# A change to a kernel

A Trainium2 kernel in raw Bass. Each change is traced through the code before it is run; then its result is given, and at the end why.

## The inputs

From the reference program:

~~~python
kernel_name = 'mk_gnn_resnorm_d1_gnn_r8_6ab0a4'
_drawn_inputs = setup_inputs
def setup_inputs(seed: int=0):
    np.random.seed(seed)
    _w = jnp.asarray
    def _rec_inputs():
        import jax
        import jax.numpy as jnp
        _gk = jax.random.key(seed)
        x = -0.0005121 + 1.001 * jax.random.normal(jax.random.fold_in(_gk, 1), (6250, 64), jnp.float32)
        src = jax.random.randint(jax.random.fold_in(_gk, 2), (200000,), 0, 6250, jnp.int32)
        dst = jax.random.randint(jax.random.fold_in(_gk, 3), (200000,), 0, 6250, jnp.int32)
        _o = jnp.argsort(dst, stable=True)
        src = src[_o]
        dst = dst[_o]
        return (x, src, dst)
    x, src, dst = _rec_inputs()
    def _L0_gnn_setup():
        import jax, jax.numpy as jnp
        import numpy as np
        N_NODES = 6250
        N_EDGES = 100000
        IN_CH = 64
        HID = 128
        OUT_CH = 64
        BN_EPS = 1e-05
        key = jax.random.key(seed)
        k = jax.random.split(key, 6)
        x = jax.random.normal(k[0], (N_NODES, IN_CH), dtype=jnp.float32)
        edge_index = jax.random.randint(k[1], (2, N_EDGES), 0, N_NODES, dtype=jnp.int64)
        gamma = jnp.ones((IN_CH,), dtype=jnp.float32)
        beta = jnp.zeros((IN_CH,), dtype=jnp.float32)
        W1 = jax.random.normal(k[2], (2 * IN_CH, HID), dtype=jnp.float32) * 0.05
        b1 = jnp.zeros((HID,), dtype=jnp.float32)
        W2 = jax.random.normal(k[3], (HID, OUT_CH), dtype=jnp.float32) * 0.05
        b2 = jnp.zeros((OUT_CH,), dtype=jnp.float32)
        return {'x': x, 'edge_index': edge_index, 'gamma': gamma, 'beta': beta, 'W1': W1, 'b1': b1, 'W2': W2, 'b2': b2}
    _L0_gnn_all = _L0_gnn_setup()
    _L0_gnn_in = {k: v for k, v in _L0_gnn_all.items() if k in ('gamma', 'beta', 'W1', 'b1', 'W2', 'b2')}
    del _L0_gnn_all
    return {'x': x, 'src': src, 'dst': dst, 'L0_gnn_gamma': _L0_gnn_in['gamma'], 'L0_gnn_beta': _L0_gnn_in['beta'], 'L0_gnn_W1': _L0_gnn_in['W1'], 'L0_gnn_b1': _L0_gnn_in['b1'], 'L0_gnn_W2': _L0_gnn_in['W2'], 'L0_gnn_b2': _L0_gnn_in['b2']}
def setup_inputs(seed=0):
    import zlib
    import numpy as np
    out = dict(_drawn_inputs(seed))
    spreads = {'L0_gnn_gamma': (1.0, 0.2),
     'L0_gnn_beta': (0.0, 0.504),
     'L0_gnn_b1': (0.0, 0.1),
     'L0_gnn_b2': (0.0, 0.1)}
    factors = {}
    for name, (base, spread) in spreads.items():
        noise = np.random.default_rng([zlib.crc32(name.encode()), seed]).standard_normal(out[name].shape)
        drawn = base * np.exp(spread * noise) if base else spread * noise
        out[name] = jnp.asarray(drawn.astype(out[name].dtype))
    for name, factor in factors.items():
        out[name] = (out[name] * factor).astype(out[name].dtype)
    return out
~~~

## The kernel

This version passes the check below. Parts that the changes do not touch are left out, as marked.

~~~python
import concourse.bass as bass
import concourse.mybir as mybir
import numpy as np
from contextlib import ExitStack
def edge_conv_program(nc, x, src, dst, gamma, beta, W1, b1, W2, b2, out):
    f32, i32, bf16 = mybir.dt.float32, mybir.dt.int32, mybir.dt.bfloat16
    ALU, ACT, AX = mybir.AluOpType, mybir.ActivationFunctionType, mybir.AxisListType
    P = 128
    N, C = x.shape
    E = src.shape[0]
    HID = W1.shape[1]
    C1 = C + 1
    TG = 4
    GE = TG * P
    WI = 2
    WE = WI * GE
    SL = 42
    NPC = 3
    SR = SL * NPC
    WB = 7
    IG = WB * WI
    ITERS = -(-E // (2 * WE * WB))
    NW = ITERS * WB
    NI = NW * WI
    S = NW * WE
    BASE = (0, E - S)
    TILES = S // P
    SB = 112
# ... lines 29 to 50 stand in the diff
    xp_dram = nc.dram_tensor("xp_dram", [N + SL, C], f32, kind="Internal").ap()
    ctx = ExitStack()
    with ctx:
        def sb(name, shape, dt=f32):
            return ctx.enter_context(nc.sbuf_tensor(name, shape, dt))
        def pb(name, shape, dt=f32):
            return ctx.enter_context(nc.psum_tensor(name, shape, dt))
        def sem(name):
            return ctx.enter_context(nc.semaphore(name))
        ident = sb("ident", [P, P])
        ones = sb("ones", [P, P])
        eps_col = sb("eps_col", [P, 1])
        part_col = sb("part_col", [P, 1])
        upper = sb("upper", [P, 1])
        slot0 = sb("slot0", [P, 1])
        slot_row = sb("slot_row", [P, SL])
        slot_rep = sb("slot_rep", [1, SR])
# ... lines 68 to 74 stand in the diff
        win_key = sb("win_key", [NW, 2])
# ... lines 76 to 87 left out
        in_order = sb("in_order", [1, 1], i32)
# ... lines 89 to 95 stand in the diff
        w_b = sb("w_b", [P, HID])
        w_ab = sb("w_ab", [C, HID])
# ... lines 98 to 100 left out
        bias1 = sb("bias1", [HID, 1])
        b2b = sb("b2b", [P, C])
# ... lines 103 to 119 stand in the diff
        norm = sb("norm", [ROWS, 5, WB])
        best = sb("best", [C1, 1 + N])
        pair_ix = sb("pair_ix", [P, 2], i32)
        pair = sb("pair", [P, 2, C])
        dst_row = sb("dst_row", [1, P], i32)
        col_row = sb("col_row", [1, P], i32)
# ... lines 126 to 136 stand in the diff
            .rearrange("p (h b e) -> p h b e", h=2, b=NB)
        last_r = hid[0:NW, :, :, :].rearrange("p a h e -> p a (h e)")
        ps_x = pb("ps_x", [P, GE])
        ps_h = pb("ps_h", [HID, 2, GE])
# ... lines 141 to 164 stand in the diff
        src_f_ready, src_ps, src_ix_ready, ix_first = sem("src_f_ready"), sem("src_ps"), sem("src_ix_ready"), sem("ix_first")
        xt_ps, xt_sb = sem("xt_ps"), sem("xt_sb")
# ... lines 167 to 171 left out
        slot_ps, slot_key_ready = sem("slot_ps"), sem("slot_key_ready")
        firsts_ready, tail_ps, tail_ready = sem("firsts_ready"), sem("tail_ps"), sem("tail_ready")
        a_ps, a_hi, a_rest, a_mid, a_lo = sem("a_ps"), sem("a_hi"), sem("a_rest"), sem("a_mid"), sem("a_lo")
        a_out = [sem(f"a_out{s}") for s in range(NS)]
# ... lines 176 to 187 stand in the diff
        rows_ps, rows_sb = sem("rows_ps"), sem("rows_sb")
        acc_ps, acc_free = sem("acc_ps"), sem("acc_free")
        end_step, end_sq, end_std, xwin_used = sem("end_step"), sem("end_sq"), sem("end_std"), sem("xwin_used")
        y_ready, y_out, tail_out = sem("y_ready"), sem("y_out"), sem("tail_out")
# ... lines 192 to 203 left out
        def edge_tiles(eng, body):
            with eng.Fori(0, E // P) as i:
                body(i, i * P)
            if E % P:
                body(E // P, E - P)
        @block.sync
# ... lines 210 to 216 stand in the diff
            sp.wait_ge(pads_ready, 2)
# ... lines 218 to 220 left out
            sp.dma_start(dst_r[0:96, 1, :], overlapped(dst, E - S - 1, 96, WE + 2, WE)).then_inc(dst_in, 16)
            sp.dma_start(dst_r[96:NW - 1, 1, :], overlapped(dst, E - S + 96 * WE - 1, NW - 97, WE + 2, WE)).then_inc(dst_in, 16)
# ... lines 223 to 229 stand in the diff
            sp.dma_start(reset_dram, reset[:, :, :].rearrange("w h e -> w (h e)")).then_inc(keys_out, 16)
# ... lines 231 to 245 left out
            def load_window(w, s):
                sp.dma_start(kb[0:SR, s, :], keys_dram[bass.ds(w, 1), :].to_broadcast([SR, 2 * WE])).then_inc(key_in[s], 16)
                for h in range(2):
                    first = sp.value_load(first_a[0:1, h, bass.ds(w, 1)], min_val=0, max_val=N)
                    sp.dma_start(aw[:, s, h, :], a_dram[bass.ds(first, SL), :, :].rearrange("n w c -> (n w) c")).then_inc(aw_in[s], 16)
# ... lines 251 to 265 stand in the diff
            def refill(b, u):
# ... lines 267 to 279 stand in the diff
                    if p + NS < WB:
                        load_window(b * WB + (p + NS), SLOT[p + NS])
                    elif p >= NS and not last:
                        load_window(b * WB + (WB + p - NS), SLOT[p - NS])
                        if p == WB - 1:
# ... lines 285 to 293 stand in the diff
                for s in range(NS):
                    sp.wait_ge(a_out[s], 32 * len(range(s, XG, NS)))
# ... lines 296 to 307 stand in the diff
                sp.wait_ge(xp_out, 48)
# ... lines 309 to 318 left out
        def _(pool):
# ... lines 320 to 329 left out
            def gather(it):
                later = not isinstance(it, int)
# ... lines 332 to 338 stand in the diff
                            pool.wait_ge(x_ps, taken)
                            pool.wait_ge(ix_in[u], copied)
# ... lines 341 to 350 left out
            with pool.If(windowed == 1):
# ... lines 352 to 364 stand in the diff
                    pool.wait_ge(ix_first, 2)
                    pool.wait_ge(g_in, loaded)
# ... lines 367 to 371 left out
        def _(act):
# ... lines 373 to 381 left out
            act.dma_start(w_a[:, :], W1[0:C, :]).then_inc(par_in, 16)
# ... lines 383 to 389 stand in the diff
            for g in range(XG):
                t0, t1 = g * TG, min(TN, g * TG + TG)
# ... lines 392 to 404 left out
            def split_mid(g):
                t0, t1 = g * TG, min(TN, g * TG + TG)
# ... lines 407 to 417 stand in the diff
            for n, (i, h) in enumerate(LAST_GROUPS):
                act.wait_ge(last_ps, n + 1)
                act.activation(last_v[:, :, :, i, h], ps_src[n % 2][:, 0:TG * NW].rearrange("p (t w) -> p t w", w=NW),
# ... lines 421 to 442 stand in the diff
                            for h in range(2):
                                act.wait_ge(hid_ps, base * 2 + (2 * k + h + 1))
# ... lines 445 to 454 stand in the diff
                    act.dma_start(pair_ix[:, 0:1], src[bass.ds(first, P)].rearrange("(p a) -> p a", a=1)).then_inc(g_in, 16)
                    act.dma_start(pair_ix[:, 1:2], dst[bass.ds(first, P)].rearrange("(p a) -> p a", a=1)).then_inc(g_in, 16)
# ... lines 457 to 472 left out
        def _(dve):
            done = [0]
            def chain(ins):
                done[0] += 1
                ins.then_inc(dve_step, 1)
                dve.wait_ge(dve_step, done[0])
            dve.memset(dst_r[0:1, 0, 0:1], -1).then_inc(pads_ready, 1)
            dve.memset(dst_r[:, 1, WE + 1:WE + 2], N).then_inc(pads_ready, 1)
# ... lines 481 to 487 stand in the diff
            first_ix = ps_src[0][:, 0:2 * SB].rearrange("p (h q) -> p q h", h=2)
# ... lines 489 to 492 left out
            dve.memset(rows[:, :, :, C:C1], 1.0).then_inc(ones_ready, 1)
# ... lines 494 to 509 stand in the diff
            dve.wait_ge(dst_in, 96)
# ... lines 511 to 544 left out
            def split_lo(g):
                n = (min(TN, g * TG + TG) - g * TG) * HID
                bank = ps_a[g % 3][0:PN, 0:n].rearrange("p (t c) -> p t c", c=HID)
# ... lines 548 to 558 stand in the diff
            dve.wait_ge(win_in, 32)
# ... lines 560 to 574 left out
            chain(dve.tensor_tensor(order[:, 3:4], order[:, 0:1], first_f[:, 0, NW:NW + 1], ALU.add))
# ... lines 576 to 617 stand in the diff
                                              ALU.is_equal).then_inc(pick_ready, 1)
                            dve.wait_ge(msg_ps, base + (j + 1))
                            if i == 0:
                                dve.wait_ge(rst_in[s], it * (32 * VISITS[s]) + 32 * (1 + SLOT[:p].count(s)))
                            if j >= 2:
                                dve.wait_ge(rows_ps, base + (j - 1))
                            if j > 0:
# ... lines 625 to 660 stand in the diff
                dve.memset(msg[C:C1, :], 1.0).then_inc(g_msg, 1)
# ... lines 662 to 696 left out
        def _(pe):
# ... lines 698 to 759 left out
            pe.matmul(ps_tail[64:ROWS, :], ones[0:1, 0:SL], first_f[:, 1, LB:NW + 1], start=True, stop=True).then_inc(tail_ps, 1)
            pe.wait_ge(weights_ready, 1)
# ... lines 762 to 780 stand in the diff
                            if j > 0:
                                pe.wait_ge(rows_sb, base + j)
# ... lines 783 to 788 stand in the diff
                            if j > 0:
                                pe.wait_ge(run_ready, base + j)
                            for h in range(2):
                                last = pe.matmul(ps_m[h * C:(h + 1) * C, :], w2[:, :], hid[:, j % 2, h, :], start=True, stop=True)
                            last.then_inc(msg_ps, 1)
                        if k < IG:
                            p, i = divmod(k, WI)
                            s = SLOT[p]
                            pe.wait_ge(onehot_ready, base + (k + 1))
# ... lines 798 to 801 left out
                            pe.wait_ge(x_sb, base + (k + 1))
# ... lines 803 to 808 stand in the diff
                            pe.wait_ge(rows_sb, base + (j + 1))
# ... lines 810 to 812 left out
                            for t in range(TG):
                                for h in range(2):
                                    last = pe.matmul(ps_acc[h * 64:h * 64 + SL, p * C1:(p + 1) * C1], pick[:, j % 2, t * 2 + h, :],
# ... lines 816 to 821 stand in the diff
                    pe.wait_ge(consts_ready, 4)
                    pe.wait_ge(g_pair_in, gathered)
                    for side in range(2):
                        last = pe.transpose(ps_x[0:C, side * P:(side + 1) * P], pair[:, side, :], ident[:, :])
# ... lines 826 to 851 left out
~~~

## The check

Each version is built for the chip and then run in the instruction-level simulator with its race detector on. The run must end, and the outputs must be finite and agree with the reference within bounds. A version can fail by a data race, a semaphore race, a deadlock, NaN or inf, wrong values, a read of memory that it has not written, or a refusal by the build. The simulator fills memory that was never written with NaN and refuses most reads of bytes that still belong to an earlier tile.

## Change 1, to the kernel above

~~~diff
--- before.py
+++ after.py
@@ -29,22 +29,29 @@
     NB = TILES // SB
     PN, TN = 125, N // 125
     XG = -(-TN // TG)
+    NOH = 10
+    EARLY, AHEAD = 6, 4
+    BT = 2 * TN
+    FILL = [(3, 0, 3, 0), (2, 2, 2, 0)] + [(2, 2, 2, 1)] * 4 + [(4, 1, 2, 1)] + [(2, 2, 2, 1)] * 6 + [(4, 1, 1, 0), (0, 1, 1, 1), (0, 1, 0, 0)]
     NS = 4
     SLOT = [p % NS for p in range(WB)]
     VISITS = [sum(SLOT[p] == s for p in range(WB)) for s in range(NS)]
     LB = NW - WB
-    HALF = IG // 2
+    SELECTED = (IG // 2 - 1, IG - 1)
+    GATHERED = [k for k in range(IG) if k not in SELECTED]
+    NG = len(GATHERED)
+    HALF = NG // 2
     ROWS = 64 + SL
     GATHERS = IG * TG * 2
-    HG = GATHERS // 2
-    GATHER_CUTS = [(0, 2), (2, 4), (4, 7)]
+    HG = HALF * TG * 2
+    GATHER_CUTS = [(0, 2), (2, 4), (4, 6)]
     SCALE = -(2.0 ** 112)
     EPS = 1e-5
     FAR = 1.0e6
     GT = -(-E // P)
     ND = 8
     assert C == 64 and HID == P and S <= E < 2 * S and TILES == NB * SB and N == PN * TN and NW <= P
-    assert E - S >= 1 and SB * TG % TG == 0 and HG // 2 * 2 <= SB * 2
+    assert E - S >= 1 and HG <= SB * 2 and sum(sum(f) for f in FILL) == BT and BT % NOH == 0
     keys_dram = nc.dram_tensor("keys_dram", [NW, 2 * WE], bf16, kind="Internal").ap()
     reset_dram = nc.dram_tensor("reset_dram", [NW, 2 * WE], bf16, kind="Internal").ap()
     a_dram = nc.dram_tensor("a_dram", [N + SL, NPC, HID], bf16, kind="Internal").ap()
@@ -68,7 +75,7 @@
         slot_key = sb("slot_key", [P, 1])
         zeros = sb("zeros", [P, NPC * HID], bf16)
         zeros_f = sb("zeros_f", [P, C])
-        src_t = sb("src_t", [P, 2, NB, P], i32)
+        src_t = sb("src_t", [P, 2 * NB * P], i32)
         src_ix = sb("src_ix", [P, NB, SB, 2], i32)
         ix = [sb(f"ix{u}", [P, HG], i32) for u in range(2)]
         dst_r = sb("dst_r", [NW, 2, WE + 2], i32)
@@ -89,7 +96,8 @@
         tail_ix = sb("tail_ix", [P, WB], i32)
         tail_f = sb("tail_f", [P, WB])
         tail_far = sb("tail_far", [P, WB])
-        xn = sb("xn", [P, TN, C])
+        xtab = sb("xtab", [P, NPC, TN, C], bf16)
+        late = sb("late", [P, 4 * GE + 2 * TG * 2 * SL + GE])
         part = sb("part", [P, C])
         part_sq = sb("part_sq", [P, C])
         w_a = sb("w_a", [C, HID])
@@ -103,17 +111,16 @@
         gam = sb("gam", [P, 1])
         bet = sb("bet", [P, 1])
         bn = sb("bn", [P, 6])
-        a_st = sb("a_st", [P, NS, TG, NPC, HID], bf16)
-        xs = sb("xs", [P, IG, TG, 2, C])
+        oh = sb("oh", [P, NOH, 2 * GE], bf16)
+        node0 = sb("node0", [P, 1])
+        minus_key = sb("minus_key", [P, 1])
+        xs = sb("xs", [P, NG, TG, 2, C])
         kb = sb("kb", [P, NS, 2 * WE], bf16)
         rb = sb("rb", [P, NS, WE], bf16)
         aw = sb("aw", [SR, NS, 2, HID], bf16)
-        xg = sb("xg", [P, 2, GE])
-        onehot = sb("onehot", [SR, 2, 2, GE], bf16)
         hid = sb("hid", [HID, 2, 2, GE])
         runmax = sb("runmax", [P, 2, GE])
         rows = sb("rows", [P, 2, TG * 2, C1])
-        pick = sb("pick", [P, 2, TG * 2, SL])
         xwin = sb("xwin", [ROWS, WB, C])
         bias2 = sb("bias2", [ROWS, WB, C])
         y = sb("y", [ROWS, WB, C])
@@ -126,11 +133,19 @@
         msg = sb("msg", [C1, P])
         acc = sb("acc", [P, C1])
         xblk = sb("xblk", [P, C])
-        res = sb("res", [P, C])
-        cen = sb("cen", [P, C])
         cen_sq = sb("cen_sq", [P, C])
         nrm = sb("nrm", [P, 5])
         yblk = sb("yblk", [P, C])
+        src_tv = src_t[:, :].rearrange("p (h b e) -> p h b e", h=2, b=NB)
+        src_b = src_t[0:PN, 0:2 * GE]
+        xn = late[:, 0:TN * C].rearrange("p (t c) -> p t c", c=C)
+        xg = late[:, 0:2 * GE].rearrange("p (u e) -> p u e", u=2)
+        onehot = late[0:SR, 2 * GE:4 * GE].bitcast(bf16).rearrange("p (u h e) -> p u h e", u=2, h=2)
+        pick = late[:, 4 * GE:4 * GE + 2 * TG * 2 * SL].rearrange("p (u n s) -> p u n s", u=2, s=SL)
+        node_key = late[0:PN, 4 * GE + 2 * TG * 2 * SL:].bitcast(bf16)
+        a_st = oh[:, :, :].rearrange("p n e -> p (n e)")[:, 0:NS * TG * NPC * HID]\
+            .rearrange("p (s t w c) -> p s t w c", s=NS, t=TG, w=NPC)
+        res, cen = part[:, :], part_sq[:, :]
         xt = best[0:C, 0:N]
         xc = kb[:, :, :].rearrange("p s e -> p (s e)").bitcast(f32)[0:PN, 0:TN * C].rearrange("p (t c) -> p t c", c=C)
         src_f = rb[:, :, :].rearrange("p s e -> p (s e)").bitcast(f32)[0:SB, 0:2 * NB * P]\
@@ -141,24 +156,26 @@
         ps_m = pb("ps_m", [P, GE])
         ps_rows = pb("ps_rows", [P, GE])
         ps_acc = pb("ps_acc", [P, GE])
-        ps_c = pb("ps_c", [P, GE])
-        ps_s = pb("ps_s", [P, GE])
+        ps_g = pb("ps_g", [P, GE])
+        ps_k = pb("ps_k", [P, GE])
         acc_v = ps_acc[0:ROWS, 0:WB * C1].rearrange("p (w c) -> p w c", c=C1)
-        one_v = ps_c[0:SR, 0:1].rearrange("p (a b) -> p a b", a=1).to_broadcast([SR, 2, GE])
-        slots_v = ps_c[:, 1:1 + SL].rearrange("p (a n) -> p a n", a=1).to_broadcast([P, TG * 2, SL])
+        slots_ps = ps_acc[:, WB * C1:WB * C1 + SL]
+        slots_v = slots_ps.rearrange("p (a n) -> p a n", a=1).to_broadcast([P, TG * 2, SL])
         ps_xt = [ps_x, ps_rows]
         ps_a = [ps_x, ps_m, ps_rows]
         ps_order = ps_acc[0:1, 0:1]
-        ps_sum = ps_s[:, 0:C]
-        ps_var = ps_s[:, 0:2]
-        ps_bias = ps_s[:, 0:1]
+        node_keys_ps = ps_k[0:PN, :].bitcast(bf16)
+        ps_sum = ps_g[:, 0:C]
+        ps_var = ps_g[:, 0:2]
+        ps_bias = ps_g[:, 0:1]
         ps_slot = ps_m[0:SR, 0:1]
         ps_tail = ps_m[0:ROWS, 0:WB + 1]
         ps_src = [ps_h[:, 0, :], ps_h[:, 1, :]]
         SRC_GROUPS = [(1, 3), (3, 5), (5, NB)]
         LAST_GROUPS = [(i, h) for i in range(WI) for h in range(2)]
         consts_ready, ones_ready, zeros_ready = sem("consts_ready"), sem("ones_ready"), sem("zeros_ready")
-        psum_consts = sem("psum_consts")
+        slots_ready, cols_ready = sem("slots_ready"), sem("cols_ready")
+        x_hi, x_rest, x_mid, x_lo = sem("x_hi"), sem("x_rest"), sem("x_mid"), sem("x_lo")
         src_first, src_in, dst_in, x_in = sem("src_first"), sem("src_in"), sem("dst_in"), sem("x_in")
         win_in, par_in = sem("win_in"), sem("par_in")
         pads_ready = sem("pads_ready")
@@ -176,12 +193,14 @@
         keys_out, xp_out = sem("keys_out"), sem("xp_out")
         dve_step = sem("dve_step")
         ix_in = [sem(f"ix_in{u}") for u in range(2)]
-        rows_in = [sem(f"rows_in{k}") for k in range(IG)]
+        rows_in = [sem(f"rows_in{k}") for k in range(NG)]
         key_in = [sem(f"key_in{s}") for s in range(NS)]
         rst_in = [sem(f"rst_in{s}") for s in range(NS)]
         aw_in = [sem(f"aw_in{s}") for s in range(NS)]
         xwin_in = sem("xwin_in")
-        onehot_ready, pick_ready = sem("onehot_ready"), sem("pick_ready")
+        src_b_in, node_key_ready, node_ps = sem("src_b_in"), sem("node_key_ready"), sem("node_ps")
+        oh_ready, oh_used = sem("oh_ready"), sem("oh_used")
+        distance, onehot_ready, pick_ready = sem("distance"), sem("onehot_ready"), sem("pick_ready")
         x_ps, x_sb = sem("x_ps"), sem("x_sb")
         hid_ps, hid_sb = sem("hid_ps"), sem("hid_sb")
         msg_ps, run_ready = sem("msg_ps"), sem("run_ready")
@@ -210,7 +229,7 @@
         def _(sp):
             for h in range(2):
                 tiles = src[BASE[h]:BASE[h] + S].rearrange("(b q e) -> q b e", q=SB, e=P)
-                sp.dma_start(src_t[0:SB, h, 0, :], tiles[:, 0, :]).then_inc(src_first, 16)
+                sp.dma_start(src_tv[0:SB, h, 0, :], tiles[:, 0, :]).then_inc(src_first, 16)
             nodes = x.rearrange("(p t) c -> p t c", t=TN)
             sp.dma_start(xn[0:112, :, :], nodes[0:112, :, :]).then_inc(x_in, 16)
             sp.dma_start(xn[112:PN, :, :], nodes[112:PN, :, :]).then_inc(x_in, 16)
@@ -223,7 +242,7 @@
             sp.dma_start(dst_r[NW - 1:NW, 1, 0:WE + 1], overlapped(dst, E - WE - 1, 1, WE + 1, WE)).then_inc(dst_in, 16)
             for h in range(2):
                 tiles = src[BASE[h]:BASE[h] + S].rearrange("(b q e) -> q b e", q=SB, e=P)
-                sp.dma_start(src_t[0:SB, h, 1:NB, :], tiles[:, 1:NB, :]).then_inc(src_in, 16)
+                sp.dma_start(src_tv[0:SB, h, 1:NB, :], tiles[:, 1:NB, :]).then_inc(src_in, 16)
             sp.wait_ge(keys_ready, 2)
             sp.dma_start(keys_dram, keys[:, :, :].rearrange("w h e -> w (h e)")).then_inc(keys_out, 16)
             sp.wait_ge(reset_ready, 1)
@@ -251,15 +270,22 @@
                 for h in range(2):
                     sp.dma_start(rb[h * C:(h + 1) * C, s, :],
                                  reset_dram[bass.ds(w, 1), h * WE:(h + 1) * WE].to_broadcast([C, WE])).then_inc(rst_in[s], 16)
+            def load_src(b, u, used):
+                if used is not None:
+                    sp.wait_ge(node_key_ready, used)
+                for h in range(2):
+                    edges = src[bass.ds(b * (IG * GE) + ((u * (IG // 2) + IG // 2 - 1) * GE + BASE[h]), GE)]
+                    sp.dma_start(src_b[:, h * GE:(h + 1) * GE],
+                                 edges.rearrange("(a e) -> a e", a=1).to_broadcast([PN, GE])).then_inc(src_b_in, 16)
             def load_nodes(b):
                 for p in range(WB):
                     for h in range(2):
                         first = sp.value_load(first_o[0:1, h, bass.ds(b * WB + p, 1)], min_val=0, max_val=N)
                         sp.dma_start(xwin[h * 64:h * 64 + SL, p, :], xp_dram[bass.ds(first, SL), :]).then_inc(xwin_in, 16)
             def store_nodes(b):
-                sp.wait_ge(y_ready, b + 1)
+                sp.wait_ge(y_ready, b + 2)
                 for p in range(WB):
-                    sp.wait_ge(y_out, b * (WB * 32) + (p * 32 + 16))
+                    sp.wait_ge(y_out, b * (WB * 32) + (p * 32 + WB * 32 + 16))
                     for h in range(2):
                         first = sp.value_load(first_o[0:1, h, bass.ds(b * WB + p, 1)], min_val=0, max_val=N - SL)
                         sp.dma_start(out[bass.ds(first, SL), :], y[h * 64:h * 64 + SL, p, :]).then_inc(y_out, 16)
@@ -267,13 +293,14 @@
                 for k in range(u * HALF, (u + 1) * HALF):
                     sp.wait_ge(rows_in[k], b * (TG * 32) + TG * 32)
                 ix_cols = src_ix[:, :, :, :].rearrange("p b q h -> p (b q h)")
-                sp.dma_start(ix[u][:, :], ix_cols[:, bass.ds(b * GATHERS + (GATHERS + u * HG), HG)]).then_inc(ix_in[u], 16)
+                sp.dma_start(ix[u][:, :], ix_cols[:, bass.ds(b * GATHERS + (GATHERS + u * (GATHERS // 2)), HG)]).then_inc(ix_in[u], 16)
             def body(b, first, last):
                 if first:
                     refill(b, 0)
-                else:
-                    sp.wait_ge(xwin_used, b)
-                    load_nodes(b)
+                sp.wait_ge(xwin_used, b + 1)
+                load_nodes(b)
+                load_src(b, 1, b * 2 + 1)
+                if not first:
                     store_nodes(b - 1)
                 for p in range(WB):
                     sp.wait_ge(run_ready, b * IG + (p + 1) * WI)
@@ -285,9 +312,13 @@
                             load_window(b * WB + (WB + NS - 1), SLOT[NS - 1])
                     if p == NS - 1 and not first and not last:
                         refill(b, 0)
+                    if p == NS - 1:
+                        load_src(0 if last else b, 2, b * 2 + 2)
                 if not last:
                     refill(b, 1)
             with sp.If(windowed == 1):
+                sp.wait_ge(src_f_ready, 2)
+                load_src(0, 0, None)
                 sp.wait_ge(weights_ready, 1)
                 sp.wait_ge(src_ix_ready, 4)
                 sp.wait_ge(keys_out, 48)
@@ -296,12 +327,11 @@
                 for p in range(NS):
                     load_window(p, SLOT[p])
                 sp.wait_ge(xp_out, 48)
-                load_nodes(0)
                 body(0, True, False)
                 with sp.Fori(1, ITERS - 1) as it:
                     body(it, False, False)
                 body(ITERS - 1, False, True)
-                sp.wait_ge(y_out, 16 + 32 * LB)
+                sp.wait_ge(y_out, 16 + 32 * WB + 32 * LB)
                 sp.wait_ge(tail_out, 16 * WB)
             with sp.Else():
                 sp.wait_ge(keys_out, 48)
@@ -332,7 +362,7 @@
                 for u in range(2):
                     for g0, g1 in GATHER_CUTS:
                         if later:
-                            taken = pool.to_reg(it * IG + (u * HALF + g1 - IG))
+                            taken = pool.to_reg(it * IG + (GATHERED[u * HALF + g1 - 1] + 1 - IG))
                             copied = pool.to_reg(it * 16)
                         pool.wait_ge(ix_first, 2)
                         if later:
@@ -352,13 +382,13 @@
                 with pool.Fori(1, ITERS) as it:
                     gather(it)
                 pool.wait_ge(tail_ready, 1)
-                pool.wait_ge(y_ready, ITERS)
-                pool.wait_ge(y_out, 16 + 32 * LB)
+                pool.wait_ge(y_ready, ITERS + 1)
+                pool.wait_ge(y_out, 16 + 32 * WB + 32 * LB)
                 for p in range(WB):
                     pool.indirect_dma_start(out[:, :], bass.IndirectOffsetOnAxis(ap=tail_ix[0:ROWS, p:p + 1], axis=0),
                                             y[:, p, :], None, bounds_check=N - 1, oob_is_err=False).then_inc(tail_out, 16)
             with pool.Else():
-                for k in range(IG):
+                for k in range(NG):
                     pool.wait_ge(rows_in[k], TG * 32)
                 def edge_tile(i, first):
                     loaded = pool.to_reg(i * 48 + 48)
@@ -383,7 +413,9 @@
             act.dma_start(w2[:, :], W2).then_inc(par_in, 16)
             act.dma_start(b1c[:, :], b1.rearrange("(c a) -> c a", a=1)).then_inc(par_in, 16)
             act.dma_start(b2b[:, :], b2.rearrange("(a c) -> a c", a=1).to_broadcast([P, C])).then_inc(par_in, 16)
-            act.sem_inc(y_out, 16)
+            act.sem_inc(y_out, 16 + 32 * WB)
+            act.sem_inc(xwin_in, 16)
+            act.sem_inc(acc_ps, IG)
             act.sem_inc(g_out, 16)
             act.sem_inc(g_acc_sb, 1)
             act.sem_inc(g_step, 6)
@@ -407,11 +439,21 @@
                 act.wait_ge(a_rest, g + 1)
                 act.activation(a_st[0:PN, g % NS, 0:t1 - t0, 1, :],
                                ps_a[g % 3][0:PN, 0:(t1 - t0) * HID].rearrange("p (t c) -> p t c", c=HID), ACT.Copy).then_inc(a_mid, 1)
+            def x_piece(g, w):
+                t0, t1 = g * TG, min(TN, g * TG + TG)
+                if w == 0:
+                    act.activation(xtab[0:PN, 0, t0:t1, :], xn[0:PN, t0:t1, :], ACT.Copy).then_inc(x_hi, 1)
+                else:
+                    act.wait_ge(x_rest, g + 1)
+                    act.activation(xtab[0:PN, 1, t0:t1, :], xn[0:PN, t0:t1, :], ACT.Copy).then_inc(x_mid, 1)
             split_hi(0)
+            x_piece(0, 0)
             for g in range(XG):
                 if g + 1 < XG:
                     split_hi(g + 1)
+                    x_piece(g + 1, 0)
                 split_mid(g)
+                x_piece(g, 1)
             act.wait_ge(step_ready, 1)
             act.activation(down[:, :, :], step[:, :, :], ACT.Relu, scale=-1.0, accum_out=order_col[:, :]).then_inc(order_ready, 1)
             last_v = last_key[:, :, :, :].rearrange("p (w i) t h -> p t w i h", i=WI)
@@ -421,22 +463,50 @@
                                ACT.Copy).then_inc(last_ready, 1)
             act.wait_ge(weights_ready, 1)
             act.wait_ge(ones_ready, 3)
+            act.wait_ge(cols_ready, 2)
+            act.wait_ge(x_lo, XG)
             act.wait_ge(flag_ready, 1)
             windowed = act.value_load(in_order[0:1, 0:1], min_val=0, max_val=1)
             with act.If(windowed == 1):
+                def node_keys(loaded, copied):
+                    act.wait_ge(src_b_in, loaded)
+                    if copied is not None:
+                        act.wait_ge(node_ps, copied)
+                    act.activation(node_key, src_b, ACT.Identity, bias=node0[0:PN, :]).then_inc(node_key_ready, 1)
+                def window_onehot(it, k):
+                    p, i = divmod(k, WI)
+                    s = SLOT[p]
+                    if i == 0:
+                        act.wait_ge(key_in[s], it * (16 * VISITS[s]) + 16 * (1 + SLOT[:p].count(s)))
+                    if k >= 2:
+                        act.wait_ge(hid_ps, it * (2 * IG) + 2 * (k - 1))
+                    act.activation(onehot[:, k % 2, :, :],
+                                   kb[0:SR, s, :].rearrange("p (h e) -> p h e", h=2)[:, :, i * GE:(i + 1) * GE],
+                                   ACT.Abs, bias=minus_key[0:SR, :]).then_inc(distance, 1)
+                    act.wait_ge(distance, it * IG + (k + 1))
+                    act.activation(onehot[:, k % 2, :, :], onehot[:, k % 2, :, :], ACT.Relu, bias=ones[0:SR, 0:1],
+                                   scale=-1.0).then_inc(onehot_ready, 1)
+                def norm_square(it):
+                    act.wait_ge(end_step, it * ND + 6)
+                    act.activation(bias2[:, :, :], acc_v[:, :, 0:C], ACT.Square).then_inc(end_sq, 1)
+                def norm_std(it):
+                    act.wait_ge(end_step, it * ND + 7)
+                    act.activation(norm[:, 3, :], norm[:, 2, :], ACT.Sqrt, bias=eps_col[0:ROWS, :], scale=1.0 / C).then_inc(end_std, 1)
+                node_keys(32, None)
                 with act.Fori(0, ITERS) as it:
                     base = it * IG
+                    window_onehot(it, 0)
                     for k in range(IG + 2):
                         if k < IG:
                             act.wait_ge(x_ps, base + (k + 1))
                             if k >= 2:
                                 act.wait_ge(hid_ps, base * 2 + 2 * (k - 1))
-                            act.activation(xg[:, k % 2, :], ps_x[:, :], ACT.Copy).then_inc(x_sb, 1)
+                            act.activation(xg[:, k % 2, :], ps_g[:, :] if k in SELECTED else ps_x[:, :], ACT.Copy).then_inc(x_sb, 1)
                         j = k - 2
                         if 0 <= j < IG:
                             act.wait_ge(rows_ps, base + (j + 1))
                             if j >= 2:
-                                act.wait_ge(acc_ps, base + (j - 1))
+                                act.wait_ge(acc_ps, base + (j - 1 + IG))
                             act.activation(rows[:, j % 2, :, 0:C], ps_rows[:, :].rearrange("p (t c) -> p t c", c=C),
                                            ACT.Copy).then_inc(rows_sb, 1)
                         if k < IG:
@@ -445,10 +515,18 @@
                                 if k >= 2:
                                     act.wait_ge(msg_ps, base + (k - 1))
                                 act.activation(hid[:, k % 2, h, :], ps_h[:, h, :], ACT.Relu, bias=bias1[:, :]).then_inc(hid_sb, 1)
-                    act.wait_ge(end_step, it * ND + 6)
-                    act.activation(bias2[:, :, :], acc_v[:, :, 0:C], ACT.Square).then_inc(end_sq, 1)
-                    act.wait_ge(end_step, it * ND + 7)
-                    act.activation(norm[:, 3, :], norm[:, 2, :], ACT.Sqrt, bias=eps_col[0:ROWS, :], scale=1.0 / C).then_inc(end_std, 1)
+                        if k == 1:
+                            norm_std(it)
+                        if k + 1 < IG:
+                            window_onehot(it, k + 1)
+                        if k == 0:
+                            norm_square(it)
+                        if k == 3:
+                            node_keys(it * 64 + 64, it * 2 + 1)
+                        if k == 11:
+                            node_keys(it * 64 + 96, it * 2 + 2)
+                norm_square(ITERS)
+                norm_std(ITERS)
             with act.Else():
                 def edge_tile(i, first):
                     act.wait_ge(g_merged, i * P + 1)
@@ -481,7 +559,7 @@
             dve.memset(first_a[:, :, :], N).then_inc(pads_ready, 1)
             dve.memset(ones[:, :], 1.0).then_inc(ones_ready, 1)
             dve.wait_ge(src_first, 32)
-            dve.tensor_copy(src_f[:, :, 0, :], src_t[0:SB, :, 0, :]).then_inc(src_f_ready, 1)
+            dve.tensor_copy(src_f[:, :, 0, :], src_tv[0:SB, :, 0, :]).then_inc(src_f_ready, 1)
             dve.memset(zeros[:, :], 0.0).then_inc(zeros_ready, 1)
             dve.memset(zeros_f[:, :], 0.0).then_inc(zeros_ready, 1)
             dve.wait_ge(src_ps, 1)
@@ -494,16 +572,16 @@
             dve.memset(eps_col[:, :], EPS).then_inc(ones_ready, 1)
             dve.memset(runmax[:, 1, GE - 1:GE], SCALE).then_inc(ones_ready, 1)
             dve.memset(xwin[:, :, :], 0.0).then_inc(zeros_ready, 1)
-            dve.memset(ps_c[:, 0:1], 1.0).then_inc(psum_consts, 1)
             dve.sem_inc(g_merged, 1)
             dve.wait_ge(consts_ready, 5)
-            dve.tensor_copy(ps_c[:, 1:1 + SL], slot_row[:, :]).then_inc(psum_consts, 1)
+            dve.tensor_copy(slots_ps, slot_row[:, :]).then_inc(slots_ready, 1)
+            dve.tensor_scalar(node0[:, :], part_col[:, :], -float(TN), 0.5, ALU.mult, ALU.add).then_inc(cols_ready, 1)
             chain(dve.tensor_scalar(upper[:, :], part_col[:, :], 64.0, -64.0, ALU.is_ge, ALU.mult))
             chain(dve.tensor_tensor(slot0[:, :], part_col[:, :], upper[:, :], ALU.add))
             dve.wait_ge(x_in, 32)
             dve.tensor_reduce(part[0:PN, :], xn[0:PN, :, :].rearrange("p t c -> p c t"), AX.X, ALU.add).then_inc(part_ready, 1)
             dve.wait_ge(src_in, 32)
-            dve.tensor_copy(src_f[:, :, 1:NB, :], src_t[0:SB, :, 1:NB, :]).then_inc(src_f_ready, 1)
+            dve.tensor_copy(src_f[:, :, 1:NB, :], src_tv[0:SB, :, 1:NB, :]).then_inc(src_f_ready, 1)
             dve.wait_ge(sum_ps, 1)
             dve.scalar_tensor_tensor(xc, ps_sum[0:PN, :].rearrange("p (a c) -> p a c", a=1).to_broadcast([PN, TN, C]), -1.0 / N,
                                      xn[0:PN, :, :], ALU.mult, ALU.add).then_inc(xc_ready, 1)
@@ -548,11 +626,23 @@
                 dve.wait_ge(a_mid, g + 1)
                 dve.tensor_tensor(a_st[0:PN, g % NS, 0:n // HID, 2, :], bank, a_st[0:PN, g % NS, 0:n // HID, 1, :],
                                   ALU.subtract).then_inc(a_lo, 1)
+            def x_piece(g, w):
+                t0, t1 = g * TG, min(TN, g * TG + TG)
+                if w == 0:
+                    dve.wait_ge(x_hi, g + 1)
+                    dve.tensor_tensor(xn[0:PN, t0:t1, :], xn[0:PN, t0:t1, :], xtab[0:PN, 0, t0:t1, :], ALU.subtract).then_inc(x_rest, 1)
+                else:
+                    dve.wait_ge(x_mid, g + 1)
+                    dve.tensor_tensor(xtab[0:PN, 2, t0:t1, :], xn[0:PN, t0:t1, :], xtab[0:PN, 1, t0:t1, :], ALU.subtract).then_inc(x_lo, 1)
+            dve.wait_ge(xt_ps, XG)
             split_rest(0)
+            x_piece(0, 0)
             for g in range(XG):
                 if g + 1 < XG:
                     split_rest(g + 1)
+                    x_piece(g + 1, 0)
                 split_lo(g)
+                x_piece(g, 1)
             take_src(2)
             dve.wait_ge(bias_ps, 1)
             dve.tensor_tensor(bias1[:, :], ps_bias, b1c[:, :], ALU.add).then_inc(weights_ready, 1)
@@ -576,42 +666,85 @@
             chain(dve.tensor_scalar(order[:, 4:5], first_f[:, 1, LB - 1:LB], -1.0, float(N - SL), ALU.mult, ALU.add))
             dve.wait_ge(slot_ps, 1)
             dve.tensor_copy(slot_key[0:SR, :], ps_slot).then_inc(slot_key_ready, 1)
+            dve.tensor_scalar(minus_key[0:SR, :], ps_slot, -1.0, None, ALU.mult).then_inc(cols_ready, 1)
             dve.wait_ge(order_ps, 1)
             chain(dve.tensor_scalar(order[:, 5:6], ps_order, -1.0, None, ALU.mult))
             chain(dve.tensor_reduce(order[:, 6:7], order[:, 1:6], AX.X, ALU.min))
             dve.tensor_scalar(in_order[:, :], order[:, 6:7], 0.0, None, ALU.is_ge).then_inc(flag_ready, 1)
-            dve.memset(ps_acc[:, :], 0.0).then_inc(acc_free, 1)
+            chain(dve.memset(ps_acc[:, 0:WB * C1], 0.0))
             dve.wait_ge(tail_ps, 1)
             chain(dve.tensor_scalar(tail_f[0:ROWS, :], ps_tail[:, 0:WB], slot0[0:ROWS, :], None, ALU.add))
             chain(dve.tensor_tensor(tail_far[0:ROWS, :], tail_f[0:ROWS, :], ps_tail[:, 1:WB + 1], ALU.is_ge))
             dve.scalar_tensor_tensor(tail_ix[0:ROWS, :], tail_far[0:ROWS, :], FAR, tail_f[0:ROWS, :], ALU.mult, ALU.add).then_inc(tail_ready, 1)
-            dve.wait_ge(slot_key_ready, 1)
-            dve.wait_ge(psum_consts, 2)
+            dve.wait_ge(slots_ready, 1)
             dve.wait_ge(last_ready, len(LAST_GROUPS))
+            dve.wait_ge(x_lo, XG)
+            for s in range(NS):
+                dve.wait_ge(a_out[s], 32 * len(range(s, XG, NS)))
             dve.wait_ge(flag_ready, 1)
             windowed = dve.value_load(in_order[0:1, 0:1], min_val=0, max_val=1)
             with dve.If(windowed == 1):
+                def take_nodes(seg):
+                    dve.wait_ge(node_key_ready, seg + 1)
+                    dve.wait_ge(oh_ready, seg * TN)
+                    dve.tensor_copy(ps_k[0:PN, :], node_key.bitcast(f32)).then_inc(node_ps, 1)
+                    dve.wait_ge(node_ps, seg + 1)
+                def node_onehot(it, n):
+                    if n % TN == 0:
+                        take_nodes(it * 2 + n // TN)
+                    if n >= NOH:
+                        dve.wait_ge(oh_used, it * BT + (n - NOH + 1))
+                    dve.tensor_scalar(oh[0:PN, n % NOH, :], node_keys_ps, n % TN + 0.5, None, ALU.is_equal).then_inc(oh_ready, 1)
+                def norm_sum(it, n0):
+                    dve.wait_ge(acc_ps, it * IG + IG)
+                    dve.tensor_tensor(bias2[:, :, :], acc_v[:, :, C:C1].to_broadcast([ROWS, WB, C]),
+                                      b2b[0:ROWS, :].rearrange("p (a c) -> p a c", a=1).to_broadcast([ROWS, WB, C]),
+                                      ALU.mult).then_inc(end_step, 1)
+                    dve.wait_ge(end_step, n0 + 1)
+                    dve.tensor_tensor(acc_v[:, :, 0:C], acc_v[:, :, 0:C], bias2[:, :, :], ALU.add).then_inc(end_step, 1)
+                    dve.wait_ge(end_step, n0 + 2)
+                    dve.wait_ge(xwin_in, it * (32 * WB) + 16)
+                    dve.scalar_tensor_tensor(acc_v[:, :, 0:C], acc_v[:, :, 0:C], 0.0, xwin[:, :, :], ALU.max, ALU.add).then_inc(end_step, 1)
+                    dve.wait_ge(end_step, n0 + 3)
+                    dve.sem_inc(xwin_used, 1)
+                    dve.tensor_reduce(norm[:, 0, :], acc_v[:, :, 0:C], AX.X, ALU.add).then_inc(end_step, 1)
+                    dve.wait_ge(end_step, n0 + 4)
+                    dve.tensor_scalar(norm[:, 1, :], norm[:, 0, :], 1.0 / C, None, ALU.mult).then_inc(end_step, 1)
+                    dve.wait_ge(end_step, n0 + 5)
+                    dve.tensor_tensor(acc_v[:, :, 0:C], acc_v[:, :, 0:C],
+                                      norm[:, 1, :].rearrange("p (w a) -> p w a", a=1).to_broadcast([ROWS, WB, C]),
+                                      ALU.subtract).then_inc(end_step, 1)
+                def norm_var(it, n0):
+                    dve.wait_ge(end_sq, it + 1)
+                    dve.tensor_reduce(norm[:, 2, :], bias2[:, :, :], AX.X, ALU.add).then_inc(end_step, 1)
+                def norm_scale(it, n0):
+                    dve.wait_ge(end_std, it + 1)
+                    dve.reciprocal(norm[:, 4, :], norm[:, 3, :]).then_inc(end_step, 1)
+                    dve.wait_ge(y_out, it * (32 * WB) + 16)
+                    dve.wait_ge(end_step, n0 + 8)
+                    dve.tensor_tensor(y[:, :, :], acc_v[:, :, 0:C],
+                                      norm[:, 4, :].rearrange("p (w a) -> p w a", a=1).to_broadcast([ROWS, WB, C]),
+                                      ALU.mult).then_inc(y_ready, 1)
+                    dve.wait_ge(y_ready, it + 1)
+                    dve.sem_inc(acc_free, 1)
+                for n in range(EARLY + AHEAD):
+                    node_onehot(0, n)
                 with dve.Fori(0, ITERS) as it:
                     base = it * IG
-                    seen = [0] * NS
+                    n = EARLY + AHEAD
                     for k in range(IG + 2):
-                        if k < IG:
-                            p, i = divmod(k, WI)
-                            s = SLOT[p]
-                            if i == 0:
-                                seen[s] += 16
-                                dve.wait_ge(key_in[s], it * (16 * VISITS[s]) + seen[s])
-                            if k >= 2:
-                                dve.wait_ge(hid_ps, base * 2 + 2 * (k - 1))
-                            dve.scalar_tensor_tensor(onehot[:, k % 2, :, :],
-                                                     kb[0:SR, s, :].rearrange("p (h e) -> p h e", h=2)[:, :, i * GE:(i + 1) * GE],
-                                                     slot_key[0:SR, :], one_v, ALU.is_equal, ALU.mult).then_inc(onehot_ready, 1)
+                        n1 = n + sum(FILL[k])
+                        if k == 0:
+                            for n in range(n, n + 3):
+                                node_onehot(it, n)
+                            n += 1
+                            norm_sum(it, it * ND)
                         j = k - 2
                         if 0 <= j < IG:
                             p, i = divmod(j, WI)
                             s = SLOT[p]
                             if j >= 2:
-                                dve.wait_ge(acc_ps, base + (j - 1))
+                                dve.wait_ge(acc_ps, base + (j - 1 + IG))
                             dve.tensor_tensor(pick[:, j % 2, :, :], slots_v,
                                               last_key[:, bass.ds(base + j, 1), :, :].rearrange("p a t h -> p (a t h)")
                                               .rearrange("p (n a) -> p n a", a=1).to_broadcast([P, TG * 2, SL]),
@@ -625,36 +758,16 @@
                                 dve.wait_ge(run_ready, base + j)
                             dve.tensor_tensor_scan(runmax[:, j % 2, :], rb[:, s, i * GE:(i + 1) * GE], ps_m[:, :],
                                                    runmax[:, (j + 1) % 2, GE - 1:GE], ALU.add, ALU.max).then_inc(run_ready, 1)
-                    n0 = it * ND
-                    dve.wait_ge(acc_ps, base + IG)
-                    dve.tensor_tensor(bias2[:, :, :], acc_v[:, :, C:C1].to_broadcast([ROWS, WB, C]),
-                                      b2b[0:ROWS, :].rearrange("p (a c) -> p a c", a=1).to_broadcast([ROWS, WB, C]),
-                                      ALU.mult).then_inc(end_step, 1)
-                    dve.wait_ge(end_step, n0 + 1)
-                    dve.tensor_tensor(acc_v[:, :, 0:C], acc_v[:, :, 0:C], bias2[:, :, :], ALU.add).then_inc(end_step, 1)
-                    dve.wait_ge(end_step, n0 + 2)
-                    dve.wait_ge(xwin_in, it * (32 * WB) + 32 * WB)
-                    dve.scalar_tensor_tensor(acc_v[:, :, 0:C], acc_v[:, :, 0:C], 0.0, xwin[:, :, :], ALU.max, ALU.add).then_inc(end_step, 1)
-                    dve.wait_ge(end_step, n0 + 3)
-                    dve.sem_inc(xwin_used, 1)
-                    dve.tensor_reduce(norm[:, 0, :], acc_v[:, :, 0:C], AX.X, ALU.add).then_inc(end_step, 1)
-                    dve.wait_ge(end_step, n0 + 4)
-                    dve.tensor_scalar(norm[:, 1, :], norm[:, 0, :], 1.0 / C, None, ALU.mult).then_inc(end_step, 1)
-                    dve.wait_ge(end_step, n0 + 5)
-                    dve.tensor_tensor(acc_v[:, :, 0:C], acc_v[:, :, 0:C],
-                                      norm[:, 1, :].rearrange("p (w a) -> p w a", a=1).to_broadcast([ROWS, WB, C]),
-                                      ALU.subtract).then_inc(end_step, 1)
-                    dve.wait_ge(end_sq, it + 1)
-                    dve.tensor_reduce(norm[:, 2, :], bias2[:, :, :], AX.X, ALU.add).then_inc(end_step, 1)
-                    dve.wait_ge(end_std, it + 1)
-                    dve.reciprocal(norm[:, 4, :], norm[:, 3, :]).then_inc(end_step, 1)
-                    dve.wait_ge(y_out, it * (32 * WB) + 16)
-                    dve.wait_ge(end_step, n0 + 8)
-                    dve.tensor_tensor(y[:, :, :], acc_v[:, :, 0:C],
-                                      norm[:, 4, :].rearrange("p (w a) -> p w a", a=1).to_broadcast([ROWS, WB, C]),
-                                      ALU.mult).then_inc(y_ready, 1)
-                    dve.wait_ge(y_ready, it + 1)
-                    dve.sem_inc(acc_free, 1)
+                        if k == 2:
+                            norm_scale(it, it * ND)
+                        for n in range(n, n1):
+                            node_onehot(it, n)
+                        n = n1
+                        if k == 1:
+                            norm_var(it, it * ND)
+                norm_sum(ITERS, ITERS * ND)
+                norm_var(ITERS, ITERS * ND)
+                norm_scale(ITERS, ITERS * ND)
             with dve.Else():
                 dve.memset(best[0:C, :], SCALE).then_inc(g_msg, 1)
                 dve.memset(best[C:C1, :], 0.0).then_inc(g_msg, 1)
@@ -762,19 +875,42 @@
             pe.wait_ge(last_ready, len(LAST_GROUPS))
             pe.wait_ge(tail_ready, 1)
             pe.wait_ge(ones_ready, 4)
+            pe.wait_ge(x_lo, XG)
             pe.wait_ge(flag_ready, 1)
             windowed = pe.value_load(in_order[0:1, 0:1], min_val=0, max_val=1)
             with pe.If(windowed == 1):
+                def select(it, n):
+                    t = n % TN
+                    pe.wait_ge(oh_ready, it * BT + (n + 1))
+                    for w in range(NPC):
+                        for h in range(2):
+                            last = pe.matmul(ps_g[h * C:(h + 1) * C, :], xtab[0:PN, w, t, :], oh[0:PN, n % NOH, h * GE:(h + 1) * GE],
+                                             start=(t == 0 and w == 0), stop=(t == TN - 1 and w == NPC - 1))
+                    last.then_inc(oh_used, 1)
+                for n in range(EARLY):
+                    select(0, n)
                 with pe.Fori(0, ITERS) as it:
                     base = it * IG
+                    n = EARLY
+                    def fill(k, spot):
+                        nonlocal n
+                        for _ in range(FILL[k][spot]):
+                            select(it, n)
+                            n += 1
                     for k in range(IG + 2):
-                        if k < IG:
+                        if k in SELECTED:
+                            fill(k, 0)
+                            pe.wait_ge(oh_used, it * BT + n)
+                            pe.sem_inc(x_ps, 1)
+                        elif k < IG:
+                            slot = GATHERED.index(k)
                             if k > 0:
                                 pe.wait_ge(x_sb, base + k)
-                            pe.wait_ge(rows_in[k], it * (TG * 32) + TG * 32)
+                            pe.wait_ge(rows_in[slot], it * (TG * 32) + TG * 32)
                             for t in range(TG):
-                                last = pe.transpose(ps_x[:, t * P:(t + 1) * P], xs[:, k, t, :, :].rearrange("p h c -> p (h c)"), ident[:, :])
+                                last = pe.transpose(ps_x[:, t * P:(t + 1) * P], xs[:, slot, t, :, :].rearrange("p h c -> p (h c)"), ident[:, :])
                             last.then_inc(x_ps, 1)
+                            fill(k, 0)
                         j = k - 2
                         if 0 <= j < IG:
                             pe.wait_ge(run_ready, base + (j + 1))
@@ -783,6 +919,9 @@
                             for t in range(TG):
                                 last = pe.transpose(ps_rows[:, t * P:(t + 1) * P], runmax[:, j % 2, t * P:(t + 1) * P], ident[:, :])
                             last.then_inc(rows_ps, 1)
+                        if k in SELECTED:
+                            pe.wait_ge(x_sb, base + (k + 1))
+                        fill(k, 1)
                         j = k - 1
                         if 0 <= j < IG:
                             pe.wait_ge(hid_sb, base * 2 + 2 * (j + 1))
@@ -803,6 +942,7 @@
                             for h in range(2):
                                 pe.matmul(ps_h[:, h, :], w_xs[h * C:(h + 1) * C, :], xg[h * C:(h + 1) * C, k % 2, :],
                                           start=False, stop=True).then_inc(hid_ps, 1)
+                        fill(k, 2)
                         j = k - 2
                         if 0 <= j < IG:
                             p, i = divmod(j, WI)
@@ -816,6 +956,7 @@
                                                      rows[:, j % 2, t * 2 + h, :], start=(i == 0 and t == 0),
                                                      stop=(i == WI - 1 and t == TG - 1))
                             last.then_inc(acc_ps, 1)
+                        fill(k, 3)
             with pe.Else():
                 def edge_tile(i, first):
                     gathered = pe.to_reg(i * 32 + 32)
~~~

### Trace

1. Hunks in order.
- Constants: NOH=10, EARLY=6, AHEAD=4, BT=2*TN=100, FILL, SELECTED=(6,13), GATHERED (12 entries), NG=12, HALF=6, HG=48, GATHER_CUTS to 6.
- SBUF: `src_t` flattened; `xtab`, `late`, `oh`, `node0`, `minus_key` added; `xn`, `xg`, `onehot`, `pick`, `node_key` become views of `late`; `a_st` a view of `oh`; `src_b` a view of `src_t`; `res`, `cen` views of `part`, `part_sq`.
- PSUM: `ps_c`, `ps_s` become `ps_g`, `ps_k`; slot numbers move to `ps_acc` columns 455..496.
- Semaphores: x_hi/x_rest/x_mid/x_lo, oh_ready/oh_used, node_*, distance; offsets on `y_out`, `xwin_in`, `acc_ps`.
- SP: `load_src`; node loads and stores shift by one iteration. Pool: gather counts. ACT: table split, window one-hot, norm steps. DVE: node one-hots, epilogue moved to the next iteration. PE: `select` and `fill`.

2. Sizes. N=6250, TN=50, XG=13, GE=512, WE=1024. E=200000 gives ITERS=ceil(200000/14336)=14, NW=98, NI=196, S=100352, TILES=784, NB=7, LB=91. `a_st` needs 4*4*3*128=6144 bf16; `oh` has 10240. `late` is 2048+2*4*2*42=672, +512 = 3232 floats; `xn` uses 3200, so it reaches into `node_key`. `src_t` row is 2*7*128=1792 words; `src_b` uses 1024. `node_key` as bf16 is 1024 wide, matching `src_b`. `ps_k` bitcast gives 1024 bf16. All shapes agree.

3. FILL sums: 6+6=12; four of (2,2,2,1)=28 → 40; (4,1,2,1)=8 → 48 at k=6; six of 7=42 → 90 at k=12; k=13 (4,1,1,0)=6 → 96; (0,1,1,1)=3 → 99; (0,1,0,0)=1 → 100. There are 2+4+1+6+1+2=16 entries = IG+2. The assertion holds, as does 100%10=0.

4. Does the PE select complete by k=6? PE starts an iteration at n=6. After k=0: 12, k=1: 18, k=2..5: 46, then `fill(6,0)` adds 4 → 50. Segment 0 ends there, and `pe.wait_ge(oh_used, it*BT + n)` waits for 50. At k=6 the rest brings n to 54, k=7..12 gives 96, k=13's first 4 gives 100, and the rest are 100..105, tiles 0..5 of the next iteration. EARLY 6 plus 100 closes the index.

5. Does the next segment overwrite `ps_g` before ACT copies it? `pe.wait_ge(x_sb, base + (k + 1))` stands before `fill(k, 1)`. In k=6 ACT's copy takes `ps_g` after `x_ps`. The transposes before it use `ps_rows`. The copy is ordered. The last iteration selects n=1400..1405 as well; those one-hots must be produced.

6. DVE production starts at 10 and each iteration ends at 110, so the last iteration needs segment 28 (n=1400). At k=0, `n1 = 10+6 = 16`; the loop `for n in range(n, n + 3)` emits 10,11,12, then n=13; later 13..15. No duplicate: `range` is evaluated with the old n, leaves n=12, and `n += 1` gives 13. End of k=13 gives 10+96=106, k=14: 109, k=15: 110. n=100 in an iteration calls `take_nodes(it*2+2)`, n=50 `take_nodes(it*2+1)`.

7. Node key supply. `node_keys(32, None)` waits 32 for `load_src(0,0,None)`, then `node_keys(it*64+64, it*2+1)` and `(it*64+96, it*2+2)`. SP loads: u=1 after `node_key_ready` 2b+1, u=2 after 2b+2. ACT's k==3 pass makes `node_key_ready` 2it+2; k==11 makes 2it+3. DVE seg 1 waits 2, seg 2 waits 3. The edge start is b*7168+(7u+6)*512; u=1 gives tile k=13 and u=2 gives 20=next iteration's k=6. The last uses b=0, in bounds. These counts close.

8. When does DVE reach n=50? After k=0: 16, k=1: 22, k=2..5: 50, k=6: 50..57. So seg 1 is taken at k=6, after scan j=4. ACT does `node_keys` at its k==3, ahead. Then it waits `oh_ready >= 50`, its own earlier work. n=100 falls in k=13 (58 after k=6, 58+42=100 after k=12), after ACT k==11. `node_ps` closes ACT's rewrite of `node_key`.

9. Could DVE and PE deadlock on `oh_used`? At k=0, DVE needs `oh_used` up to n-9: n=12 needs 3, already from EARLY. n=15 needs 6. During k=1: n=21 needs 12, PE reaches 12 at the end of its k=0. At k=2, n=28 needs 19; PE fills after k=1: 18, and `fill(2,0)` gives 20. DVE emits these after the scan for j=0, which needs `msg_ps` 1, issued in PE's k=1. PE's `fill(2,0)` precedes its `run_ready` wait. PE k=2 needs one-hots up to 24; at that time DVE has 22 from its k=1 end. n=22 and 23 are needed in `fill(2,1)`/`fill(2,2)`: DVE k=2 follows scan j=0. PE's `run_ready` is that same scan. No cycle.

10. At k=6 DVE ends at 58, needing `oh_used` 48; PE has 46 before and 50 after `fill(6,0)`, which needs one-hots to 49, in hand from DVE k=5. At k=13 DVE ends at 106, needing 96 from PE's k=12; at k=14 DVE reaches 109, needing 99, met in `fill(13,0)`. k=15 needs 100. Next iteration's PE `fill(0,0)` needs n=8, made. The lead closes.

11. Epilogue. `norm_sum(it)` waits `acc_ps >= it*14+14`; ACT's initial `sem_inc(acc_ps, IG)` supplies 14 for it=0, where `ps_acc` is zeroed. `acc_ps` for group j is base+j+1+14, so `j - 1 + IG` matches two back. `norm_square` at ACT k==0 waits `end_step` 6; `norm_var` at DVE k==1 supplies 7; `norm_std` at ACT k==1 waits 7, and DVE `norm_scale` at k==2 waits `end_std`. Does ACT's k==1 get blocked on something behind DVE k==2? Its `window_onehot(it,1)` and hid copies need PE only; `hid_ps` for k=1 needs PE k=1, which needs one-hots through 17; DVE has 16 after k=0 and 22 after k=1.

12. Does DVE k=1 wait on ACT? `norm_var` needs `end_sq`, at ACT's end of k=0. ACT k=0 needs `x_ps` and `hid_ps` of PE k=0, whose fills use at most n=11. Closed. The first accumulation of PE at k=2 must wait for `acc_free`; those lines, 810 to 812 of the old file, are left out. With the count unchanged, first `sem_inc` now comes after `norm_scale(0)`, `acc_free` it+1, and the removed start increment keeps that numbering. `norm_scale` stands at k==2 after the scan of j=0, needing nothing of accumulation j=0.

13. Slot columns. `slots_ps` lies in bank `ps_acc`, columns 455..496; bank conflicts between DVE `pick` reads and PE accumulation writes are the question. `pick` for j is read with `slots_v` from `ps_acc` while PE may be accumulating j-1 into the same bank. The DVE wait is `acc_ps >= base + (j - 1 + IG)`, the completion of j-2 only.14. Test that against the orders available. DVE k=3 builds `pick` for j=1 right after its k=2 scan and node one-hots. PE k=2 accumulates j=0 after `run_ready` and `rows_sb`. DVE waits neither for `acc_ps` of j=0 (`if j >= 2` skips even j-2) nor for anything PE issues after it: n=28 needs `oh_used` 19, reached in `fill(2,0)` before that accumulation. PE's accumulation waits only for pick 0. So the DVE read of columns 455.. and PE's writes of columns 0..64 in bank `ps_acc`, in shared quadrants, are unordered. The bytes differ, but the Trainium skill's PSUM page says collision is by bank × quadrant, disjoint columns included. The removed `ps_c` held these constants away from PE.

15. Remaining places. `xtab`: `dve.wait_ge(xt_ps, XG)` protects `xn` before subtraction, and hi/mid/lo are chained. Keys of 0.5..49.5 are exact in bf16. `late` reuse waits `x_lo` on ACT, DVE and PE; `oh` over `a_st` waits `a_out`. `src_b` waits `src_f_ready` 2. PE's `sem_inc(x_ps, 1)` follows a completed `oh_used`, so it cannot overtake earlier transposes. Stores: 13*7*32=2912=32*91, plus 240, meets the final wait. Norm for it=0 reads the zeroed `xwin` and is never stored.

16. Weighing. Arithmetic and semaphores close; the one open access is the PSUM bank shared by `slots_v` reads and accumulation. It recurs at nearly every j, so a check that follows banks would meet it in the first iteration; one that follows bytes alone would pass. The forecast is a bank conflict, with real doubt.

Verdict before the run: it fails with a data race (chance of passing: 46 in 100).

### Result

The version failed with a data race.

~~~text
PsumBankConflict: PSUM bank conflict (core 0): PE WRITE(ps_m) and the earlier DVE READ(ps_m) both use PSUM bank 3, partitions 0-31, and nothing orders them: the earlier instruction is DVE instruction #113 and engine PE is only synchronized with DVE instructions through #112.
Prior Instruction I-3834 : DVE TensorScalarPtr out=[dt.float32@minus_key_set:[[1, 126], [1, 1]]] in=[dt.float32@ps_m_set:[[512, 126], [1, 1]], -1] op0=AluOpType.mult reverse0=False op1=AluOpType.bypass reverse1=False apply_transpose=False is_tensor_scalar_addr=False is_scalar_tensor_tensor=False is_tensor_tensor_scan=False negate_second_output=False  update:S[cols_ready]++1
Current Instruction I-4961 :  PE Matmult wait:S[slot_key_ready]>=1 out=[dt.float32@ps_m_set:[[512, 64], [1, 8]]] in=[dt.float32@first_f_set+91:[[198, 1], [1, 8]], dt.float32@ones_set:[[128, 1], [1, 64]]] start_tensor_calc=True stop_tensor_calc=True tile_size=(32, 64) tile_position=(0, 0) 
~~~

## Trying a fix

The message pairs DVE #113, the `minus_key` read of `ps_slot`, with PE's `ps_tail` matmul; both use bank 3 through `ps_m`. PE waits `slot_key_ready` 1, signalled by the preceding copy, so it is synchronized only through #112. The change added `minus_key` after that signal. Reading `slot_key` in SBUF, after a wait on its copy, leaves `ps_m` alone and adds no PE wait. The same slip is at `slots_v`: pick j reads bank `ps_acc` while PE may still accumulate j-1 there, since DVE waits for `base + j - 1 + IG`, only through j-2. It must wait for `base + j + IG` from j=1 on; `norm_sum` covers j=0. All eight banks are taken, so waiting keeps the change's layout.

~~~diff
--- before.py
+++ after.py
@@ -667,5 +667,6 @@
             dve.wait_ge(slot_ps, 1)
             dve.tensor_copy(slot_key[0:SR, :], ps_slot).then_inc(slot_key_ready, 1)
-            dve.tensor_scalar(minus_key[0:SR, :], ps_slot, -1.0, None, ALU.mult).then_inc(cols_ready, 1)
+            dve.wait_ge(slot_key_ready, 1)
+            dve.tensor_scalar(minus_key[0:SR, :], slot_key[0:SR, :], -1.0, None, ALU.mult).then_inc(cols_ready, 1)
             dve.wait_ge(order_ps, 1)
             chain(dve.tensor_scalar(order[:, 5:6], ps_order, -1.0, None, ALU.mult))
@@ -744,6 +745,6 @@
                             p, i = divmod(j, WI)
                             s = SLOT[p]
-                            if j >= 2:
-                                dve.wait_ge(acc_ps, base + (j - 1 + IG))
+                            if j >= 1:
+                                dve.wait_ge(acc_ps, base + (j + IG))
                             dve.tensor_tensor(pick[:, j % 2, :, :], slots_v,
                                               last_key[:, bass.ds(base + j, 1), :, :].rearrange("p a t h -> p (a t h)")
~~~

The only read of `ps_slot` left is the copy that signals PE, and each pick read now follows the previous accumulation. The new wait should not deadlock: accumulation j-1 stands at PE's k=j+1, whose selects reach at most 6 plus the FILL sum, while DVE has already made 10 plus that sum. PE likely waits for `pick_ready` in left-out lines, ordering the reverse direction. The main risk is another fault in the rewritten loop, which the early stop hid. Chance of passing: 73 in 100.

The patched version passed the check.

The patched version passed in the simulator, though not on a chip; the run confirms that the bank conflict is gone. The patch cures it: the copy is again the last printed read of `ps_slot`. The wait for `base + (j + IG)` was not tested alone, so the run does not prove it was needed; it gives up overlap of pick j with accumulation j-1. The forecast's `pick_ready` wait is a guess at left-out lines. The pair at `slots_v` is not "the same slip": there DVE's read does not wait for PE's earlier write, while in `ps_m` PE's write does not wait for DVE's last read.

## Why change 1 failed

The deciding rule, that a semaphore attached to an instruction covers that instruction and not a later one, comes from the code and the message. Before the change the copy was the last printed read of `ps_slot`, so its own increment freed the bank. The Trainium skill's PSUM page says a PE write and a VectorE read in one bank and quadrant at once raise an error, so a chip can go wrong.

The trace in hindsight. The class was right by a wrong cause: steps 13 and 14 decided it with `slots_v` in `ps_acc`, while the message names `ps_m`. The `slots_v` pair is unordered in the printed lines, but no run shows it; the patched version orders it with a wait before each pick from j=1 on.

Step 16 is false: "Arithmetic and semaphores close; the one open access" omits the `minus_key` read of `ps_slot`, which no step examined. Also false there: "one that follows bytes alone would pass"; `ps_slot` and `ps_tail` share column 0.

Step 9: "n=22 and 23 are needed in `fill(2,1)`/`fill(2,2)`"; `fill(2,1)` selects 20 and 21, `fill(2,2)` selects 22 and 23.

Step 11 is wrong in detail: ACT calls `window_onehot(it,1)` at its k==0, where it waits only on ACT's own `distance`, and the call at k==1 is `window_onehot(it,2)`, after `norm_std`; `hid_ps` for k=1 is issued before `fill(1,2)`, so it needs one-hots through 15, not 17. Its conclusion is not affected.

Step 12 rested on left-out lines for PE's `acc_free` wait, and so did step 14 for "PE's accumulation waits only for pick 0".

To carry over. When a change adds another read of a PSUM region after an instruction whose increment already lets PE reuse that bank, check whether any wait that PE passes before its next write there covers the new read.
